# A change to a kernel

A Trainium2 kernel in raw Bass. Each change is traced through the code before it is run; then its result is given, and at the end why.

## The inputs

The reference program's inputs, by name, type and shape:

~~~text
x: float32 [2, 64, 64, 256]
L0_conv_Wq: float32 [256, 256]
L0_conv_Wk: float32 [256, 256]
L0_conv_Wv1: float32 [256, 256]
L0_conv_Wv2: float32 [256, 256]
L0_conv_Wo: float32 [256, 256]
L0_conv_ln_agg_g: float32 [256]
L0_conv_ln_agg_b: float32 [256]
L0_conv_W1: float32 [256, 512]
L0_conv_b1: float32 [512]
L0_conv_W2: float32 [512, 256]
L0_conv_b2: float32 [256]
L0_conv_ln_out_g: float32 [256]
L0_conv_ln_out_b: float32 [256]
L1_conv_mh_in_w: float32 [1160, 256]
L1_conv_mh_conv_w: float32 [640, 1, 4]
L1_conv_mh_conv_b: float32 [640]
L1_conv_mh_dt_bias: float32 [8]
L1_conv_mh_A_log: float32 [8]
L1_conv_mh_D: float32 [8]
L1_conv_mh_norm_w: float32 [512]
L1_conv_mh_out_w: float32 [256, 512]
L1_conv_mv_in_w: float32 [1160, 256]
L1_conv_mv_conv_w: float32 [640, 1, 4]
L1_conv_mv_conv_b: float32 [640]
L1_conv_mv_dt_bias: float32 [8]
L1_conv_mv_A_log: float32 [8]
L1_conv_mv_D: float32 [8]
L1_conv_mv_norm_w: float32 [512]
L1_conv_mv_out_w: float32 [256, 512]
L1_conv_fc_w: float32 [256, 1024]
L1_conv_fc_b: float32 [256]
~~~

## The kernel

This version passes the check below. Parts that the changes do not touch are left out, as marked.

~~~python
from contextlib import ExitStack
import concourse.bass as bass
from concourse import mybir
F32 = mybir.dt.float32
F32R = mybir.dt.float32r
ALU = mybir.AluOpType
ACT = mybir.ActivationFunctionType
AX_X = mybir.AxisListType.X
P = 128
BANK = 512
B, N, E = 2, 64, 256
H = 8
DK = E // H
PAIRS = H // 2
TOK = B * N * N
KT = E // P
F = 2 * E
FT = F // P
STRIPS = 4
STRIP_D = DK // STRIPS
SPLIT = (("hi", "hi"), ("lo", "hi"), ("hi", "lo"))
# ... lines 22 to 33 left out
CHUNK = 512
TT = CHUNK // P
SEQS = CHUNK // L
NCHUNK = TOK // CHUNK
A_LOG_MAX = 80.0
def need(eng, sem, value):
    if isinstance(value, int) and value <= 0:
        return
    eng.wait_ge(sem, value)
def need_apart(eng, passed, *waits):
    for sem, value in waits:
        need(eng, sem, value)
    eng.sem_inc(passed, 1)
class Tools:
    def __init__(self, nc, ctx, tag):
        self.nc, self.ctx, self.tag = nc, ctx, tag
    def sb(self, name, shape, dt=F32):
        return self.ctx.enter_context(self.nc.sbuf_tensor(f"{self.tag}_{name}", shape, dt))
    def banks(self, n=8):
        return [self.ctx.enter_context(self.nc.psum_tensor(f"{self.tag}_bank{i}", [P, BANK], F32)) for i in range(n)]
    def sem(self, name):
        return self.nc.alloc_semaphore(name=f"{self.tag}_{name}")
class Chain:
    def __init__(self, eng, sem, base=0):
        self.eng, self.sem, self.base, self.n = eng, sem, base, 0
# ... lines 59 to 65 left out
    def link(self, ins):
        self.mark(ins)
        self.wait()
# ... lines 69 to 73 left out
def block_attention(nc, x, W, qk_dram, v_dram, out_dram):
# ... lines 75 to 90 left out
    with ExitStack() as ctx:
        t_ = Tools(nc, ctx, "att")
        sb, sem = t_.sb, t_.sem
        bank = t_.banks(NB)
        X_ = [ctx.enter_context(nc.psum_tensor(f"att_x{u}", [P, BANK], F32)) for u in range(2)]
        v2ps = ctx.enter_context(nc.psum_tensor("att_v2ps", [P, 3 * BANK], F32))
# ... lines 97 to 105 left out
            wqk_ = {n: e_.sb(f"wqk_{n}", [P, 2, KT, E], F32R) for n in ("hi", "lo")}
            qk = [e_.sb(f"qk{u}", [P, 4, CHUNK]) for u in range(2)]
        att = [sb("att0", [P, B * N, N])]
# ... lines 109 to 114 left out
            wv_ = {n: e_.sb(f"wv_{n}", [P, KT, 2 * E], F32R) for n in ("hi", "lo")}
            xT = {n: [e_.sb(f"xT{u}_{n}", [P, KT, CHUNK], F32R) for u in range(2)] for n in ("hi", "lo")}
# ... lines 117 to 129 left out
        qk_w_loaded, v_w_loaded, w_split = sem("qk_w_loaded"), sem("v_w_loaded"), sem("w_split")
# ... lines 131 to 143 left out
        part = [v2ps[:, u * BANK:(u + 1) * BANK] for u in range(3)]
# ... lines 145 to 167 left out
        def _(sp):
# ... lines 169 to 177 left out
            def load_k(n, c):
                need(sp, scored, n * NG + (c - 1) * (KL // LB))
                for b in range(B):
                    for h2 in range(2):
                        lo = (2 * b + h2) * DK
# ... lines 183 to 189 left out
            def load_v1(c, half):
                for h2 in range(2):
                    sp.dma_start(v1[half][h2 * N:(h2 + 1) * N, :, :],
                                 v1_dram[c // 2, c % 2, h2][:, half * (N // 2):(half + 1) * (N // 2)])\
                        .then_inc(v1_loaded[half], 16)
            def store(c, e):
                pr, b = c // 2, c % 2
                sp.wait_ge(o_copied, c * N + (e + 1) * EB)
                rows = out_dram[pr * 2 * DK:(pr + 1) * 2 * DK, b * N * N + e * EB * N:b * N * N + (e + 1) * EB * N]
                for d8 in range(STRIP_D):
                    sp.dma_start(rows.rearrange("(x d) (i j) -> d x i j", d=STRIP_D, i=EB)[d8],
                                 ev[e % 2][d8:P:16, :, d8 * N:(d8 + 1) * N]).then_inc(o_stored[e % 2], 16)
# ... lines 202 to 260 left out
        PIECES = [(lo, min(lo + BANK // N, DD)) for lo in range(0, DD, BANK // N)]
# ... lines 262 to 273 left out
        def _(pool):
# ... lines 275 to 279 left out
            def norm(n, k):
                pool.wait_ge(inverted, n * NK + k + 1)
                v = raw[:, k * JK:(k + 1) * JK, :, :]
                pool.tensor_tensor(v, v, rinv[:, k * JK:(k + 1) * JK, :].unsqueeze(3).broadcast_to((P, JK, 2, N)),
                                   ALU.mult).then_inc(normed, 1)
            for t in range(XN):
                for e in range(2):
                    pool.wait_ge(qk_by[e], 2 * t + 2)
                pool.dma_start(qk_out[:, :, t * CHUNK:(t + 1) * CHUNK], qk[t % 2][:, :, :]).then_inc(qk_stored[t % 2], 16)
# ... lines 289 to 305 left out
        def _(dve):
# ... lines 307 to 311 left out
            def invert(n, k):
                js = slice(k * JK, (k + 1) * JK)
                dve.wait_ge(exped, n * NK + k + 1)
                if n == 0 or k >= SUMS_BY_ACT:
                    dve.tensor_reduce(rsum[:, js, :], raw[:, js, :, :], AX_X, ALU.add).then_inc(summed, 1)
# ... lines 317 to 322 left out
            def split_w(n):
                src, loaded, parts = ((wqk[:, :, :, :], qk_w_loaded, wqk_),
                                      (wv[:, :, :, :].rearrange("p k v n -> p k (v n)"), v_w_loaded, wv_))[n]
                hi, lo = (parts[h][:] for h in ("hi", "lo"))
                dve.wait_ge(loaded, 32)
                dve.tensor_copy(hi, src).then_inc(w_split, 1)
                dve.wait_ge(w_split, 2 * n + 1)
                dve.tensor_tensor(lo, src, hi, ALU.subtract).then_inc(w_split, 1)
            def xT_lo(u):
                if u < 2 * XN:
                    for k in range(KT):
                        dve.wait_ge(xT_hi_ready, 2 * u + k + 1)
                        dve.tensor_tensor(xT["lo"][u % 2][:, k, :], T_[u // XN][k], xT["hi"][u % 2][:, k, :],
                                          ALU.subtract).then_inc(xT_lo_ready, 1)
# ... lines 337 to 387 left out
        def _(pe):
# ... lines 389 to 417 left out
            def row(c, i):
# ... lines 419 to 453 left out
            def project_v(v, tile):
# ... lines 455 to 457 left out
                if v == 0:
                    pe.wait_ge(w_split, 4)
# ... lines 460 to 468 left out
            pe.wait_ge(w_split, 2)
# ... lines 470 to 484 left out
            for t in range(PAIRS * STEPS):
# ... lines 486 to 489 left out
                for i in (0, 1):
                    row(t // (N // 2), t % (N // 2) * 2 + i)
# ... lines 492 to 497 left out
        def _(act):
            act.wait_ge(w_zeroed, 2)
            def copy_scores(n, g):
# ... lines 501 to 503 left out
                act.activation(raw[:, :, :, g * LB:(g + 1) * LB],
                               X_[g % 2][:, :].rearrange("p (l h j) -> p j h l", l=LB, h=2), ACT.Copy, scale=-SCALE)\
                    .then_inc(s_copied, 1)
            def exps(n, j0, j1):
                for j in range(j0, j1):
                    if j % JK == 0:
                        act.wait_ge(least_found, n * NK + j // JK + 1)
                    for h in range(2):
                        a = raw[:, j, h, :]
                        if n == 0 or j >= SUMS_BY_ACT * JK:
                            ins = act.activation(a, a, ACT.Exp, scale=-1.0, bias=least[:, j, h:h + 1])
                        else:
                            ins = act.activation(a, a, ACT.Exp, scale=-1.0, bias=least[:, j, h:h + 1],
# ... lines 517 to 519 left out
            def copy_att(n, g):
# ... lines 521 to 524 left out
                act.activation(att[n % 2][:, :, g * JB:(g + 1) * JB],
                               X_[g % 2][:, :].rearrange("p (j m) -> p m j", j=JB), ACT.Copy).then_inc(t_copied, 1)
            def turn_v2_of_pool(c):
                act.wait_ge(v2_loaded, c * 32 + 32)
                need(act, av_by_pool, (c - 1) * (N // 2))
                act.activation(v2sb[c % 2][:, :, :], v2raw[:, DD:], ACT.Copy).then_inc(v2_in_sb, 1)
            def turn_v2(c, i):
# ... lines 532 to 537 left out
                lo, hi = PIECES[i]
                act.activation(v2d[:, lo:hi], v2raw[:, lo:hi], ACT.Copy).then_inc(v2_in_ps, 1)
            def build(c, k):
                half = k // 4
                if k % 4 == 0:
                    act.wait_ge(v1_loaded[half], c * 32 + 32)
                need(act, i_done, (c * 8 + k - 1) * WB)
                for h2 in range(2):
                    r = slice(h2 * N, (h2 + 1) * N)
                    act.activation(w[k % 2][r, :, :, h2 * 16:h2 * 16 + STRIP_D],
                                   v1[half][r, (k % 4) * WB:(k % 4 + 1) * WB, :]
                                   .rearrange("p i (s d) -> p i s d", s=STRIPS), ACT.Copy).then_inc(w_built, 1)
            def evict(c, i):
# ... lines 551 to 554 left out
                act.activation(ev[e % 2][:, i % EB, :], bank[(c * N + i) % NB][:, :], ACT.Copy).then_inc(o_copied, 1)
# ... lines 556 to 559 left out
            def xT_hi(u):
                if u < 2 * XN:
# ... lines 562 to 565 left out
                    for k in range(KT):
                        act.wait_ge(transposed, 2 * u + k + 1)
                        act.activation(xT["hi"][u % 2][:, k, :], T_[u // XN][k], ACT.Copy).then_inc(xT_hi_ready, 1)
            def evict_qk(t, m):
# ... lines 570 to 572 left out
                act.activation(qk[t % 2][:, m, :], Q_[(4 * t + m) % 6], ACT.Copy).then_inc(qk_by[0], 1)
            def evict_v(v, tile):
# ... lines 575 to 577 left out
                act.activation(vs[v % 2][:, tile, :], bank[(TT * v + tile) % NB][:, :], ACT.Copy).then_inc(v_by[0], 1)
# ... lines 579 to 622 left out
class Carried:
    def __init__(self, nc, ctx):
        t_ = Tools(nc, ctx, "dt")
        n = TOK // P
        self.win_hi = [t_.sb(f"win_hi{d}", [P, KT, DT0], F32R) for d in range(2)]
        self.win_lo = [t_.sb(f"win_lo{d}", [P, KT, DT0], F32R) for d in range(2)]
# ... lines 629 to 632 left out
def per_head(v, n):
    return v[:, :].unsqueeze(1).broadcast_to((P, n, NH))
def block_mlp(nc, x, attn_dram, W, x1, mamba, carried):
    with ExitStack() as ctx:
        t_ = Tools(nc, ctx, "mlp")
        sb, sem = t_.sb, t_.sem
        bank = t_.banks()
        WO_, HID_, OUT_ = bank[0:2], bank[2:6], bank[6:8]
        ORDER = (2, 3, 0, 1)
        HN = TOK // P // 2
        ident = sb("ident", [P, P])
        wo, w1, w2 = sb("wo", [P, KT, E]), sb("w1", [P, KT, F]), sb("w2", [P, FT, E])
        b1 = sb("b1", [P, FT])
        row = {n: sb(n, [P, E]) for n in ("g1", "be1", "b2", "g2", "be2")}
        eps = sb("eps", [P, 1])
        att = [sb(f"att{u}", [P, KT, CHUNK]) for u in range(2)]
# ... lines 649 to 656 stand in the diff
        std = [sb(f"std{n}", [P, TT]) for n in range(2)]
        rstd = [sb(f"rstd{n}", [P, TT]) for n in range(2)]
        wdt = sb("wdt", [P, KT, 32])
        x1T, raw_rows = sb("x1T", [P, KT, CHUNK]), sb("raw_rows", [P, P])
        win = sb("win", [P, KT, DT0])
        raw, dt, step_, dtb, nega = carried.raw, carried.dt, carried.step, carried.dtb, carried.nega
        ident_set, w_loaded, eps_set = sem("ident_set"), sem("w_loaded"), sem("eps_set")
        wo_loaded, rows_loaded = sem("wo_loaded"), sem("rows_loaded")
        in_loaded = [sem(f"in_loaded{u}") for u in range(2)]
# ... lines 666 to 672 stand in the diff
        o_stored = [sem(f"o_stored{u}") for u in range(2)]
        wdt_zeroed, wdt_loaded, win_loaded, win_split, dtw_loaded = (sem("wdt_zeroed"), sem("wdt_loaded"), sem("win_loaded"),
                                                                     sem("win_split"), sem("dtw_loaded"))
        x1_turned, x1T_copied, rows_done, rows_copied = (sem("x1_turned"), sem("x1T_copied"), sem("rows_done"),
                                                         sem("rows_copied"))
        raw_done, raw_copied = sem("raw_done"), sem("raw_copied")
# ... lines 679 to 688 stand in the diff
            def load(c, u):
# ... lines 690 to 695 stand in the diff
                sp.wait_ge(o_ready, c + 1)
                sp.dma_start(rows_out[c], o[u][:, :, :]).then_inc(o_stored[u], 16)
            def load_win(d):
                need(sp, win_split, 2 * KT * d)
                sp.dma_start(win[:, :, :], mamba[d]["in_wT"][:, 0:DT0].rearrange("(k p) n -> p k n", p=P))\
                    .then_inc(win_loaded, 16)
            sp.dma_start(wo[:, :, :], W["Wo"].rearrange("(k p) n -> p k n", p=P)).then_inc(wo_loaded, 16)
            load(0, 0)
            for n, name in (("g1", "ln_agg_g"), ("be1", "ln_agg_b"), ("b2", "b2"), ("g2", "ln_out_g"),
                            ("be2", "ln_out_b")):
                sp.dma_start(row[n][:, :], W[name].partition_broadcast(P)).then_inc(rows_loaded, 16)
            sp.dma_start(b1[:, :], W["b1"]).then_inc(rows_loaded, 16)
            load(1, 1)
            sp.dma_start(w1[:, :, :], W["W1"].rearrange("(k p) n -> p k n", p=P)).then_inc(w_loaded, 16)
            sp.dma_start(w2[:, :, :], W["W2"].rearrange("(k p) n -> p k n", p=P)).then_inc(w_loaded, 16)
            sp.wait_ge(wdt_zeroed, 1)
            for d in range(2):
                sp.dma_start(wdt[:, :, d * NH:(d + 1) * NH], mamba[d]["in_wT"][:, DT0:].rearrange("(k p) n -> p k n", p=P))\
                    .then_inc(wdt_loaded, 16)
                sp.dma_start(dtb[d][:, :], mamba[d]["dt_bias"].partition_broadcast(P)).then_inc(dtw_loaded, 16)
                sp.dma_start(nega[d][:, :], mamba[d]["A_log"].partition_broadcast(P)).then_inc(dtw_loaded, 16)
            for c in range(NCHUNK):
                load(c + 2, c % 2)
# ... lines 719 to 725 stand in the diff
        @block.gpsimd
        def _(pool):
# ... lines 728 to 753 stand in the diff
                if c >= NCHUNK:
                    return
                pe.wait_ge(h_ready, c + 1)
                for k in range(KT):
                    for t in range(TT):
                        mm = pe.transpose(WO_[k][:, t * P:(t + 1) * P], h[u][:, t, k * P:(k + 1) * P], ident[:, :])
                    mm.then_inc(h_turned, 1)
            def turn_x1(c):
                if c < 0:
                    return
                pe.wait_ge(o_ready, c + 1)
                pe.wait_ge(hid_ready, FT * min(c + 2, NCHUNK))
                need(pe, rows_copied, c)
                need(pe, raw_copied, 2 * c)
                for k in range(KT):
                    for t in range(TT):
                        mm = pe.transpose(HID_[k][:, t * P:(t + 1) * P], o[c % 2][:, t, k * P:(k + 1) * P], ident[:, :])
                    mm.then_inc(x1_turned, 1)
            def rows_of_dt(c):
# ... lines 773 to 777 left out
                for k in range(KT):
                    for t in range(TT):
                        mm = pe.matmul(HID_[0][t * 32:(t + 1) * 32, 0:P], wdt[:, k, :], x1T[:, k, t * P:(t + 1) * P],
                                       start=(k == 0), stop=(k == KT - 1))
                mm.then_inc(rows_done, 1)
            def turn_rows(c):
                if c < 0:
                    return
# ... lines 786 to 820 stand in the diff
                turn_x1(c - 2)
                mlp(c, c % 2)
            for c in (NCHUNK - 2, NCHUNK - 1):
                turn_x1(c)
                rows_of_dt(c)
                turn_rows(c)
# ... lines 827 to 840 stand in the diff
                need(act, rows_done, c)
                for k in range(KT):
                    act.wait_ge(x1_turned, 2 * c + k + 1)
                    act.activation(x1T[:, k, :], HID_[k][:, :], ACT.Copy).then_inc(x1T_copied, 1)
            def copy_rows(c):
                if c < 0:
# ... lines 847 to 849 left out
                act.activation(raw_rows[:, :], HID_[0][:, 0:P], ACT.Copy).then_inc(rows_copied, 1)
            def copy_raw(c):
# ... lines 852 to 854 left out
                for d in range(2):
                    act.activation(raw[d][:, c * TT:(c + 1) * TT, :],
                                   HID_[1][:, 0:P].rearrange("p (t h) -> p t h", t=TT)[:, :, d * NH:(d + 1) * NH],
                                   ACT.Copy).then_inc(raw_copied, 1)
            def relu(c, u):
# ... lines 860 to 865 stand in the diff
                    if i == 1:
# ... lines 867 to 875 stand in the diff
                    copy_hT(c + 1, 1 - c % 2)
                root(1, c)
                if c == 4:
                    act.wait_ge(nega_chain, 2)
                    for d in range(2):
# ... lines 881 to 890 left out
            for c in (NCHUNK - 2, NCHUNK - 1):
                copy_x1T(c)
                copy_rows(c)
                copy_raw(c)
            act.wait_ge(prod_ready, 1)
            act.activation(step_["u"][:, 0:HN, :], step_["u"][:, 0:HN, :], ACT.Exp)
# ... lines 897 to 904 stand in the diff
                chain.mark(ins)
                need_apart(dve, passed, (f_chain if n == 0 else b_chain, chain.value()))
                for t in range(TT):
                    ins = dve.bn_aggr(mv[n][:, t, :], stats[n][:, t, :])
                ins.then_inc(moments[n], 1)
                dve.wait_ge(moments[n], c + 1)
                dve.wait_ge(rooted[n], c + 1)
                chain.link(dve.reciprocal(rstd[n][:, :], std[n][:, :]))
                for t in range(TT):
# ... lines 914 to 925 stand in the diff
                    dve.tensor_tensor(h[u][:, s, :], WO_[half][:, :].rearrange("p (t e) -> p t e", t=2),
# ... lines 927 to 942 stand in the diff
                layer_norm(1, c, chain, hb[u], o[u], row["g2"], row["be2"], o_ready)
            def softplus(c):
                s = {n: v[:, 0:HN, :] for n, v in step_.items()}
                if c == 3:
                    dve.wait_ge(dtw_loaded, 64)
                    for d in range(2):
                        dve.tensor_scalar(nega[d][:, :], nega[d][:, :], A_LOG_MAX, None, ALU.min).then_inc(nega_chain, 1)
                if c == 6:
                    dve.wait_ge(nega_chain, 4)
                    for d in range(2):
                        dve.tensor_scalar(nega[d][:, :], nega[d][:, :], -1.0, None, ALU.mult).then_inc(nega_chain, 1)
                if c == 10:
                    dve.wait_ge(raw_copied, NCHUNK)
                    dve.tensor_tensor(s["x"], raw[0][:, 0:HN, :], per_head(dtb[0], HN), ALU.add).then_inc(dt_chain, 1)
                    dve.wait_ge(dt_chain, 1)
                    dve.scalar_tensor_tensor(out=s["e"], in0=s["x"], scalar=-1.0, in1=s["x"],
                                             op0=ALU.mult, op1=ALU.max).then_inc(x_ready, 1)
                if c == 12:
                    dve.wait_ge(e_ready, 1)
                    dve.tensor_scalar(s["u"], s["e"], 1.0, None, ALU.add).then_inc(dt_chain, 1)
                    dve.wait_ge(dt_chain, 2)
                    dve.scalar_tensor_tensor(out=s["d"], in0=s["u"], scalar=-1.0, in1=s["e"],
                                             op0=ALU.add, op1=ALU.subtract).then_inc(u_ready, 1)
                if c == 14:
                    dve.wait_ge(u_ready, 1)
                    dve.wait_ge(r_ready, 1)
                    dve.tensor_tensor(s["d"], s["d"], s["r"], ALU.mult).then_inc(dt_chain, 1)
                    dve.wait_ge(dt_chain, 3)
                    dve.tensor_tensor(s["lnu"], s["lnu"], s["d"], ALU.subtract).then_inc(dt_chain, 1)
                    dve.wait_ge(dt_chain, 4)
                    dve.scalar_tensor_tensor(out=dt[0][:, 0:HN, :], in0=s["x"], scalar=0.0, in1=s["lnu"],
                                             op0=ALU.max, op1=ALU.add).then_inc(dt_chain, 1)
                    dve.wait_ge(dt_chain, 5)
# ... lines 976 to 981 stand in the diff
                back(c, c % 2)
                softplus(c)
def block_mamba(nc, W2, x1, out, prev, carried, dt_dram):
    with ExitStack() as ctx:
        t_ = Tools(nc, ctx, "mb")
        sb, sem = t_.sb, t_.sem
# ... lines 988 to 995 left out
        ALL = 2 * NCHUNK
        DT_LINKS = 4
# ... lines 998 to 1001 left out
        win_hi, win_lo = carried.win_hi, carried.win_lo
        raw, dtt, step_of_dt, dtb, nega = carried.raw, carried.dt, carried.step, carried.dtb, carried.nega
        wf = [sb(f"wf{d}", [P, CT, E]) for d in range(2)]
        cw, cb = [[sb(f"{n}{d}", shape) for d in range(2)] for n, shape in (("cw", [P, GR, TAPS]), ("cb", [P, GR]))]
        dskip, normw = [[sb(f"{n}{d}", [P, CT]) for d in range(2)] for n in ("dskip", "normw")]
        bias = sb("bias", [P, E])
# ... lines 1008 to 1010 left out
        xT_hi, xT_lo = sb("xT_hi", [P, KT, CHUNK], F32R), sb("xT_lo", [P, KT, CHUNK], F32R)
        cv = sb("cv", [P, GR, CHUNK])
        xc = [sb(f"xc{u}", [P, CT, CHUNK]) for u in range(2)]
        zs = [sb(f"zs{u}", [P, CT, CHUNK]) for u in range(2)]
        bc = sb("bc", [DS, 2, CHUNK])
# ... lines 1016 to 1019 left out
        y = sb("y", [P, CT, CHUNK])
        ssr = sb("ssr", [P, CHUNK])
# ... lines 1022 to 1026 left out
        const_set, w_loaded, out_w_loaded = sem("const_set"), sem("w_loaded"), sem("out_w_loaded")
# ... lines 1028 to 1035 left out
        in_loaded = [sem(f"in_loaded{u}") for u in range(2)]
# ... lines 1037 to 1049 left out
        PARTS = [(0, HN, NT, -1), (1, 0, NT, 6)]
# ... lines 1051 to 1055 left out
        X_GROUP = [i for i, g in enumerate(GROUPS) if g[0] == "x"]
        Z_GROUP = [i for i, g in enumerate(GROUPS) if g[0] == "z"]
        XTOK_BANK = (1, 2, 0, 1)
        def way(c):
            return c // NCHUNK
        def io_value(c):
            n = c // 2 + 1
            rows_only = min(n, NCHUNK // 2)
# ... lines 1064 to 1069 left out
        def _(sp):
            def move(name, c, tile, to_dram, done):
# ... lines 1072 to 1075 left out
                for b in range(B):
                    for q in range(2):
                        a = tile[q * L:(q + 1) * L, 2 * b:2 * b + 2, :]
                        d = grid[name][b, q, :, c - NCHUNK]
                        sp.dma_start(*((d, a) if to_dram else (a, d))).then_inc(done, 16)
            def load_x1(c):
                if c < ALL:
                    need(sp, turned, 2 * (c - 1))
                    move("x", c, xin[c % 2], False, in_loaded[c % 2])
            def load_prev(c):
                if NCHUNK <= c < ALL:
                    if c == NCHUNK:
                        for u in range(2):
                            sp.wait_ge(o_stored[u], NCHUNK // 2 * 16)
                    sp.wait_ge(out_read, TT * (c - 1))
                    move("p", c, pv[c % 2], False, pv_loaded[c % 2])
            def load_decay(c):
                if c < ALL:
                    need(sp, scanned, PAIR * c)
                    for q in range(2):
                        src = dt_dram[way(c)].rearrange("(g q n) -> g q n", g=4, q=2)[c % NCHUNK // 4, q]
# ... lines 1097 to 1105 left out
            for d, w in enumerate(W2):
                sp.dma_start(cw[d][:], w["conv_w"]).then_inc(w_loaded, 16)
                sp.dma_start(cb[d][:], w["conv_b"]).then_inc(w_loaded, 16)
            for d, w in enumerate(W2):
# ... lines 1110 to 1113 left out
                if d == 0:
                    load_x1(1)
                    sp.dma_start(bias[:, :], w["fc_b"].partition_broadcast(P)).then_inc(out_w_loaded, 16)
# ... lines 1117 to 1123 left out
            for k in range(ALL + 1):
# ... lines 1125 to 1130 left out
                for n, (d, n0, n1, first) in enumerate(PARTS):
# ... lines 1132 to 1145 left out
        def _(pool):
# ... lines 1147 to 1158 left out
            def inject(c):
                if c in (NCHUNK // 2, NCHUNK):
                    pool.wait_ge(dt_ready, c // (NCHUNK // 2))
                for p in range(PAIR):
                    pool.tensor_tensor(inj[:, p], diag[:, :].unsqueeze(1).broadcast_to((P, NH, L)),
# ... lines 1164 to 1178 left out
        def _(pe):
# ... lines 1180 to 1194 left out
            def turn_decay(n, b):
                _, n0, n1, _ = PARTS[n]
# ... lines 1197 to 1201 left out
            def turn_x1(c):
                pe.wait_ge(in_loaded[c % 2], io_value(c))
# ... lines 1204 to 1323 left out
        def _(act):
            def copy_x1(c):
                need(act, proj_done, NG * c)
                for k in range(KT):
                    act.wait_ge(turned, 2 * c + k + 1)
                    act.activation(xT_hi[:, k, :], PR_[(2, 0)[k]][:, :], ACT.Copy).then_inc(xT_copied, 1)
# ... lines 1330 to 1340 left out
            def silu_bc(c):
                act.wait_ge(conv_done, GR * c + 1)
                need(act, g_done, c)
                for n in range(2):
                    r = slice(n * DS, (n + 1) * DS)
                    act.activation(bc[:, n, :], cv[r, CT, :], ACT.Silu, bias=cb[way(c)][r, CT:CT + 1]).then_inc(bc_silued, 1)
            def silu_x(c, m):
                need(act, y_read, 4 * (c - 1))
                act.wait_ge(conv_done, GR * c + m + 2)
                act.activation(xc[c % 2][:, m, :], cv[:, m, :], ACT.Silu, bias=cb[way(c)][:, m:m + 1]).then_inc(x_silued, 1)
            def copy_xtok(c):
                need(act, y_done, 4 * c)
                for p in range(PAIR):
                    act.wait_ge(xtok_done, PAIR * c + p + 1)
                    act.activation(xtok[:, p, :], PR_[XTOK_BANK[p]][:, :], ACT.Copy).then_inc(xtok_copied, 1)
            def square(c, half):
                act.wait_ge(gated, 2 * c + half + 1)
                s = slice(2 * half, 2 * half + 2)
                act.activation(zs[c % 2][:, s, :], y[:, s, :], ACT.Square).then_inc(squared, 1)
            def copy_sums(c):
                act.wait_ge(ss_done, c + 1)
                need(act, col_done, c)
                act.activation(ssr[:, :], PR_[1][:, :], ACT.Copy).then_inc(ss_copied, 1)
            def exp_negative(n):
                _, n0, n1, _ = PARTS[n]
# ... lines 1366 to 1368 left out
            def log_and_inverse(n):
                _, n0, n1, _ = PARTS[n]
# ... lines 1371 to 1375 left out
            def decay_of(n):
                _, n0, n1, _ = PARTS[n]
                act.wait_ge(prod_ready, n + 1)
                act.activation(step_of_dt["u"][:, n0:n1, :], step_of_dt["u"][:, n0:n1, :], ACT.Exp).then_inc(dA_ready, 1)
            def copy_dAT(n, b):
                _, n0, n1, _ = PARTS[n]
# ... lines 1382 to 1390 left out
            act.wait_ge(w_loaded, 16 * 4)
# ... lines 1392 to 1426 left out
        def _(dve):
# ... lines 1428 to 1431 left out
            def scale_by_norm(d):
                dve.wait_ge(folded, d + 1)
                for m in range(CT):
                    dve.tensor_scalar(wf[d][:, m, :], (YA_, YB_)[d][m // 2][:, (m % 2) * E:(m % 2 + 1) * E],
                                      normw[d][:, m:m + 1], None, ALU.mult).then_inc(wf_ready, 1)
# ... lines 1437 to 1439 left out
            def parts_of(n):
                d, n0, n1, _ = PARTS[n]
                return d, n1 - n0, {name: t[:, n0:n1, :] for name, t in step_of_dt.items()}, slice(n0, n1)
            def dt_of_raw(n):
                d, count, s, r = parts_of(n)
                chain = Chain(dve, dt_chain, DT_LINKS * n)
# ... lines 1446 to 1448 left out
                dve.scalar_tensor_tensor(out=s["e"], in0=s["x"], scalar=-1.0, in1=s["x"],
                                         op0=ALU.mult, op1=ALU.max).then_inc(x_ready, 1)
            def one_plus(n):
                d, count, s, r = parts_of(n)
                chain = Chain(dve, dt_chain, DT_LINKS * n + 1)
                dve.wait_ge(e_ready, n + 1)
                chain.link(dve.tensor_scalar(s["u"], s["e"], 1.0, None, ALU.add))
                dve.scalar_tensor_tensor(out=s["d"], in0=s["u"], scalar=-1.0, in1=s["e"],
                                         op0=ALU.add, op1=ALU.subtract).then_inc(u_ready, 1)
            def softplus(n):
                d, count, s, r = parts_of(n)
                chain = Chain(dve, dt_chain, DT_LINKS * n + 2)
# ... lines 1461 to 1464 left out
                dve.scalar_tensor_tensor(out=dtt[d][:, r, :], in0=s["x"], scalar=0.0, in1=s["lnu"],
                                         op0=ALU.max, op1=ALU.add).then_inc(dt_ready, 1)
# ... lines 1467 to 1490 left out
            def scan(c, p):
# ... lines 1492 to 1495 left out
                dve.tensor_tensor_scan(S[:, p, :], dAb[:, p, :], inj[:, p].rearrange("p h t -> p (h t)"),
                                       0.0, ALU.mult, ALU.add).then_inc(scanned, 1)
# ... lines 1498 to 1504 left out
            def add_skip(c, half):
# ... lines 1506 to 1508 left out
                for q in range(2):
                    dve.wait_ge(y_done, 4 * c + 2 * half + q + 1)
                    for hp in range(2):
                        m = 2 * half + hp
                        pq = "p (a q t) -> p q a t"
                        ins = dve.scalar_tensor_tensor(
# ... lines 1515 to 1519 left out
            def gate(c, half):
                dve.wait_ge(y_read, 4 * c + 2 * half + 2)
                dve.wait_ge(z_silued, CT * c + 2 * half + 2)
                s = slice(2 * half, 2 * half + 2)
                dve.tensor_tensor(y[:, s, :], y[:, s, :], zs[c % 2][:, s, :], ALU.mult).then_inc(gated, 1)
            def mean_square(c):
                dve.wait_ge(col_done, c + 1)
                dve.tensor_scalar(ms[:, :], PR_[1][:, 0:TT], 1.0 / DI, EPS, ALU.mult, ALU.add).then_inc(col_read, 1)
            def scale_out(c, t):
                if t == 0:
                    if way(c):
                        dve.wait_ge(pv_loaded[c % 2], 64 * ((c - NCHUNK) // 2 + 1))
# ... lines 1532 to 1535 left out
                dve.scalar_tensor_tensor(out=ot[c % 2][:, t, :], in0=YA_[t // 2][:, (t % 2) * E:(t % 2 + 1) * E],
                                         scalar=rstd[:, t:t + 1], in1=pv[c % 2][:, t, :] if way(c) else bias[:, :],
                                         op0=ALU.mult, op1=ALU.add).then_inc(out_read, 1)
# ... lines 1539 to 1598 left out
def build(nc, T, out):
    def scratch(name, shape):
        return nc.dram_tensor(name, shape, F32, kind="Internal").ap()
# ... lines 1602 to 1613 left out
    with ExitStack() as ctx:
        carried = Carried(nc, ctx)
# ... lines 1616 to 1649 left out
~~~

## The check

Each version is built for the chip and then run in the instruction-level simulator with its race detector on. The run must end, and the outputs must be finite and agree with the reference within bounds. A version can fail by a data race, a semaphore race, a deadlock, NaN or inf, wrong values, a read of memory that it has not written, or a refusal by the build. The simulator fills memory that was never written with NaN and refuses most reads of bytes that still belong to an earlier tile. The race detector takes semaphore waits and drains, with what follows from them, as order. Queue order serves between TensorE's matmuls and transposes, except in the row-tile case below; on another engine it does not order a compute instruction's write after an earlier compute instruction's read, whatever the distance. It also counts as data races, when nothing orders them, two engines on one PSUM bank and 32-partition quadrant, reads included; two matmuls from different row tiles of one tiling mode into one bank and quadrant; and two Pool instructions in which different Q7 cores both read or both write the same 16 partitions, the cores being counted from each operand's start partition. A wait on an engine's compute instruction covers its earlier compute instructions. Most reads of SBUF or PSUM bytes last written under another tensor's name are refused, padding included.

## Change 1, to the kernel above

~~~diff
--- before.py
+++ after.py
@@ -649,8 +649,12 @@
         xin = [sb(f"xin{u}", [P, TT, E]) for u in range(2)]
         h = [sb(f"h{u}", [P, TT, E]) for u in range(2)]
         hb = [sb(f"hb{u}", [P, TT, E]) for u in range(2)]
-        hT = [sb(f"hT{u}", [P, KT, CHUNK]) for u in range(2)]
+        hT = {n: [sb(f"hT{u}_{n}", [P, KT, CHUNK], F32R) for u in range(2)] for n in ("hi", "lo")}
+        wo_, w1_, w2_ = [{n: sb(f"{w}_{n}", shape, F32R) for n in ("hi", "lo")}
+                         for w, shape in (("wo", [P, KT, E]), ("w1", [P, KT, F]), ("w2", [P, FT, E]))]
+        att_ = {n: sb(f"att_{n}", [P, KT, CHUNK], F32R) for n in ("hi", "lo")}
         hid = sb("hid", [P, FT, CHUNK])
+        hid_ = {n: sb(f"hid_{n}", [P, FT, CHUNK], F32R) for n in ("hi", "lo")}
         o = [sb(f"o{u}", [P, TT, E]) for u in range(2)]
         stats = [sb(f"stats{n}", [P, TT, 6]) for n in range(2)]
         mv = [sb(f"mv{n}", [P, TT, 2]) for n in range(2)]
@@ -666,7 +670,9 @@
         wo_done, added = sem("wo_done"), sem("added")
         moments, rooted = [sem(f"moments{n}") for n in range(2)], [sem(f"rooted{n}") for n in range(2)]
         f_chain, b_chain = sem("f_chain"), sem("b_chain")
-        h_ready, h_turned, hT_ready = sem("h_ready"), sem("h_turned"), sem("hT_ready")
+        h_ready, h_turned, hT_hi_ready, hT_lo_ready = sem("h_ready"), sem("h_turned"), sem("hT_hi_ready"), sem("hT_lo_ready")
+        w_split, att_hi_ready, att_lo_ready = sem("w_split"), sem("att_hi_ready"), sem("att_lo_ready")
+        hid_hi_ready, hid_lo_ready, o_gained = sem("hid_hi_ready"), sem("hid_lo_ready"), sem("o_gained")
         hid_done, hid_ready, w2_done, w2_added = sem("hid_done"), sem("hid_ready"), sem("w2_done"), sem("w2_added")
         o_ready, b2_added = sem("o_ready"), sem("b2_added")
         passed = sem("passed")
@@ -679,10 +685,12 @@
         nega_chain, dt_chain, x_ready, e_ready, u_ready = (sem("nega_chain"), sem("dt_chain"), sem("x_ready"),
                                                            sem("e_ready"), sem("u_ready"))
         ln_ready, r_ready, prod_ready = sem("ln_ready"), sem("r_ready"), sem("prod_ready")
-        LINKS = (4, 4)
+        LINKS = (4, 3)
         rows_in = x.rearrange("(c t p) e -> c p t e", t=TT, p=P)
         rows_out = x1.rearrange("(c t p) e -> c p t e", t=TT, p=P)
         attv = attn_dram.rearrange("(k p) t -> p k t", p=P)
+        def wide(v):
+            return v[:, :].unsqueeze(1).broadcast_to((P, TT, E))
         block = ctx.enter_context(nc.Block())
         @block.sync
         def _(sp):
@@ -690,6 +698,7 @@
                 if c >= NCHUNK:
                     return
                 need(sp, added, 2 * c - 2)
+                need(sp, att_lo_ready, c - 1)
                 sp.dma_start(att[u][:, :, :], attv[:, :, c * CHUNK:(c + 1) * CHUNK]).then_inc(in_loaded[u], 16)
                 sp.dma_start(xin[u][:, :, :], rows_in[c]).then_inc(in_loaded[u], 16)
             def store(c, u):
@@ -719,7 +728,7 @@
                 store(c, c % 2)
                 if c == 2:
                     load_win(0)
-                if c == 5:
+                if c == 8:
                     load_win(1)
             for u in range(2):
                 sp.wait_ge(o_stored[u], NCHUNK // 2 * 16)
@@ -728,26 +737,70 @@
             pool.memset(eps[:, :], EPS).then_inc(eps_set, 1)
             make_identity(pool, ident, ident_set)
             pool.memset(wdt[:, :, :], 0.0).then_inc(wdt_zeroed, 1)
-            for d in range(2):
+            def split_weights(n, w, parts):
+                pool.tensor_copy(parts["hi"][:, :, :], w[:, :, :]).then_inc(w_split, 1)
+                pool.wait_ge(w_split, 2 * n + 1)
+                pool.tensor_tensor(parts["lo"][:, :, :], w[:, :, :], parts["hi"][:, :, :], ALU.subtract).then_inc(w_split, 1)
+            def att_lo(c):
+                if c < NCHUNK:
+                    pool.wait_ge(att_hi_ready, c + 1)
+                    need(pool, wo_done, 2 * c)
+                    pool.tensor_tensor(att_["lo"][:, :, :], att[c % 2][:, :, :], att_["hi"][:, :, :], ALU.subtract)\
+                        .then_inc(att_lo_ready, 1)
+            def hid_lo(c):
+                need(pool, w2_done, 2 * c)
+                for i, m in enumerate(ORDER):
+                    pool.wait_ge(hid_ready, FT * c + i + 1)
+                    pool.tensor_tensor(hid_["lo"][:, m, :], hid[:, m, :], hid_["hi"][:, m, :], ALU.subtract)\
+                        .then_inc(hid_lo_ready, 1)
+            def add_be2(c):
+                pool.wait_ge(o_gained, c + 1)
+                pool.tensor_tensor(o[c % 2][:, :, :], o[c % 2][:, :, :], wide(row["be2"]), ALU.add).then_inc(o_ready, 1)
+            def add_b2(c):
+                if c < NCHUNK:
+                    pool.wait_ge(h_ready, c + 1)
+                    need(pool, o_gained, c - 1)
+                    pool.tensor_tensor(hb[c % 2][:, :, :], h[c % 2][:, :, :], wide(row["b2"]), ALU.add).then_inc(b2_added, 1)
+            def win_hi(d):
                 pool.wait_ge(win_loaded, 16 * d + 16)
                 for k in range(KT):
                     pool.tensor_copy(carried.win_hi[d][:, k], win[:, k]).then_inc(win_split, 1)
+            def win_lo(d, k):
                 pool.wait_ge(win_split, 2 * KT * d + KT)
-                for k in range(KT):
-                    pool.tensor_tensor(carried.win_lo[d][:, k], win[:, k], carried.win_hi[d][:, k], ALU.subtract)\
-                        .then_inc(win_split, 1)
-                pool.wait_ge(win_split, 2 * KT * d + 2 * KT)
+                pool.tensor_tensor(carried.win_lo[d][:, k], win[:, k], carried.win_hi[d][:, k], ALU.subtract)\
+                    .then_inc(win_split, 1)
+            pool.wait_ge(wo_loaded, 16)
+            split_weights(0, wo, wo_)
+            att_lo(0)
+            pool.wait_ge(w_loaded, 32)
+            split_weights(1, w1, w1_)
+            att_lo(1)
+            split_weights(2, w2, w2_)
+            pool.wait_ge(rows_loaded, 16 * 6)
+            add_b2(0)
+            for c in range(NCHUNK):
+                att_lo(c + 2)
+                hid_lo(c)
+                if c > 0:
+                    add_be2(c - 1)
+                add_b2(c + 1)
+                for d in range(2):
+                    if c == 4 + 6 * d:
+                        win_hi(d)
+                    if c in (5 + 6 * d, 6 + 6 * d):
+                        win_lo(d, c - 5 - 6 * d)
+            add_be2(NCHUNK - 1)
         @block.tensor
         def _(pe):
             pe.wait_ge(ident_set, 2)
-            pe.wait_ge(wo_loaded, 16)
+            pe.wait_ge(w_split, 2)
             def times_wo(c, u):
-                pe.wait_ge(in_loaded[u], (c // 2) * 32 + 32)
-                need(pe, hT_ready, 2 * c)
+                pe.wait_ge(att_lo_ready, c + 1)
+                need(pe, hT_lo_ready, 2 * c)
                 for t in range(TT):
-                    for k in range(KT):
-                        mm = pe.matmul(WO_[t // 2][:, (t % 2) * E:(t % 2 + 1) * E], att[u][:, k, t * P:(t + 1) * P],
-                                       wo[:, k, :], start=(k == 0), stop=(k == KT - 1))
+                    for n, (k, xn, wn) in enumerate([(k, xn, wn) for k in range(KT) for xn, wn in SPLIT]):
+                        mm = pe.matmul(WO_[t // 2][:, (t % 2) * E:(t % 2 + 1) * E], att_[xn][:, k, t * P:(t + 1) * P],
+                                       wo_[wn][:, k, :], start=(n == 0), stop=(n == 3 * KT - 1))
                     if t % 2:
                         mm.then_inc(wo_done, 1)
             def turn_h(c, u):
@@ -786,35 +839,43 @@
                 pe.wait_ge(rows_copied, c + 1)
                 pe.transpose(HID_[1][:, 0:P], raw_rows[:, :], ident[:, :]).then_inc(raw_done, 1)
             def mlp(c, u):
-                pe.wait_ge(hT_ready, 2 * c + 2)
+                pe.wait_ge(hT_lo_ready, 2 * c + 2)
                 for i, m in enumerate(ORDER):
                     need(pe, hid_ready, FT * (c - 1) + i + 1)
                     if c >= 2 and m == 0:
                         pe.wait_ge(rows_copied, c - 1)
                     if c >= 2 and m == 1:
                         pe.wait_ge(raw_copied, 2 * (c - 1))
-                    for k in range(KT):
-                        mm = pe.matmul(HID_[m][:, :], w1[:, k, m * P:(m + 1) * P], hT[u][:, k, :],
-                                       start=(k == 0), stop=(k == KT - 1))
+                    for n, (k, xn, wn) in enumerate([(k, xn, wn) for k in range(KT) for xn, wn in SPLIT]):
+                        mm = pe.matmul(HID_[m][:, :], w1_[wn][:, k, m * P:(m + 1) * P], hT[xn][u][:, k, :],
+                                       start=(n == 0), stop=(n == 3 * KT - 1))
                     mm.then_inc(hid_done, 1)
                     if i == 0:
                         rows_of_dt(c - 2)
                     if i == 1:
                         turn_rows(c - 2)
                 need(pe, w2_added, 2 * c)
-                for t in range(TT):
-                    for i, k in enumerate(ORDER):
-                        if t == 0:
-                            pe.wait_ge(hid_ready, FT * c + i + 1)
-                        mm = pe.matmul(OUT_[t // 2][:, (t % 2) * E:(t % 2 + 1) * E], hid[:, k, t * P:(t + 1) * P],
-                                       w2[:, k, :], start=(i == 0), stop=(i == FT - 1))
-                    if t % 2:
-                        mm.then_inc(w2_done, 1)
-                    if t == 2:
-                        turn_h(c + 1, 1 - u)
+                times_w2(c, 0, "hi")
+                times_w2(c, 2, "hi")
+                times_w2(c, 0, "lo")
+                times_w2(c, 1, "hi")
+                times_w2(c, 1, "lo").then_inc(w2_done, 1)
+                times_w2(c, 2, "lo")
+                turn_h(c + 1, 1 - u)
+                times_w2(c, 3, "hi")
+                times_w2(c, 3, "lo").then_inc(w2_done, 1)
+            def times_w2(c, t, part):
+                for i, k in enumerate(ORDER):
+                    if t == 0:
+                        pe.wait_ge(hid_hi_ready if part == "hi" else hid_lo_ready, FT * c + i + 1)
+                    for wn in ("hi", "lo") if part == "hi" else ("hi",):
+                        mm = pe.matmul(OUT_[t // 2][:, (t % 2) * E:(t % 2 + 1) * E], hid_[part][:, k, t * P:(t + 1) * P],
+                                       w2_[wn][:, k, :], start=(part == "hi" and i == 0 and wn == "hi"),
+                                       stop=(part == "lo" and i == FT - 1))
+                return mm
             times_wo(0, 0)
             turn_h(0, 0)
-            pe.wait_ge(w_loaded, 32)
+            pe.wait_ge(w_split, 6)
             for c in range(NCHUNK):
                 if c + 1 < NCHUNK:
                     times_wo(c + 1, 1 - c % 2)
@@ -827,14 +888,18 @@
         @block.scalar
         def _(act):
             act.wait_ge(eps_set, 1)
-            act.wait_ge(rows_loaded, 16 * 6)
+            def att_hi(c):
+                if c < NCHUNK:
+                    act.wait_ge(in_loaded[c % 2], (c // 2) * 32 + 32)
+                    need(act, wo_done, 2 * c)
+                    act.activation(att_["hi"][:, :, :], att[c % 2][:, :, :], ACT.Copy).then_inc(att_hi_ready, 1)
             def root(n, c):
                 act.wait_ge(moments[n], c + 1)
                 act.activation(std[n][:, :], mv[n][:, :, 1], ACT.Sqrt, bias=eps[:, :]).then_inc(rooted[n], 1)
             def copy_hT(c, u):
                 for k in range(KT):
                     act.wait_ge(h_turned, 2 * c + k + 1)
-                    act.activation(hT[u][:, k, :], WO_[k][:, :], ACT.Copy).then_inc(hT_ready, 1)
+                    act.activation(hT["hi"][u][:, k, :], WO_[k][:, :], ACT.Copy).then_inc(hT_hi_ready, 1)
             def copy_x1T(c):
                 if c < 0:
                     return
@@ -860,6 +925,7 @@
                 need(act, w2_done, 2 * c)
                 for i, m in enumerate(ORDER):
                     act.wait_ge(hid_done, FT * c + i + 1)
+                    act.activation(hid_["hi"][:, m, :], HID_[m][:, :], ACT.Relu, bias=b1[:, m:m + 1]).then_inc(hid_hi_ready, 1)
                     act.activation(hid[:, m, :], HID_[m][:, :], ACT.Relu, bias=b1[:, m:m + 1]).then_inc(hid_ready, 1)
                     if i == 0:
                         copy_rows(c - 2)
@@ -867,9 +933,13 @@
                         copy_raw(c - 2)
                         if c + 1 < NCHUNK:
                             root(0, c + 1)
+            att_hi(0)
+            att_hi(1)
+            act.wait_ge(rows_loaded, 16 * 6)
             root(0, 0)
             copy_hT(0, 0)
             for c in range(NCHUNK):
+                att_hi(c + 2)
                 copy_x1T(c - 2)
                 relu(c, c % 2)
                 if c + 1 < NCHUNK:
@@ -897,8 +967,6 @@
         @block.vector
         def _(dve):
             dve.wait_ge(rows_loaded, 16 * 6)
-            def wide(v):
-                return v[:, :].unsqueeze(1).broadcast_to((P, TT, E))
             def layer_norm(n, c, chain, v, out, gain, bias, done):
                 for t in range(TT):
                     ins = dve.bn_stats(stats[n][:, t, :], v[:, t, :])
@@ -914,12 +982,17 @@
                     ins = dve.tensor_scalar(out[:, t, :], v[:, t, :], mv[n][:, t, 0:1], rstd[n][:, t:t + 1],
                                             ALU.subtract, ALU.mult)
                 chain.link(ins)
-                chain.link(dve.tensor_tensor(out[:, :, :], out[:, :, :], wide(gain), ALU.mult))
+                gained = dve.tensor_tensor(out[:, :, :], out[:, :, :], wide(gain), ALU.mult)
+                if n == 1:
+                    gained.then_inc(o_gained, 1)
+                    return
+                chain.link(gained)
                 dve.tensor_tensor(out[:, :, :], out[:, :, :], wide(bias), ALU.add).then_inc(done, 1)
             def front(c, u):
                 chain = Chain(dve, f_chain, c * LINKS[0])
                 dve.wait_ge(in_loaded[u], (c // 2) * 32 + 32)
                 need(dve, h_turned, 2 * c - 2)
+                need(dve, b2_added, c - 1)
                 for half in range(2):
                     dve.wait_ge(wo_done, 2 * c + half + 1)
                     s = slice(2 * half, 2 * half + 2)
@@ -927,16 +1000,22 @@
                                       xin[u][:, s, :], ALU.add).then_inc(added, 1)
                 dve.wait_ge(added, 2 * c + 2)
                 layer_norm(0, c, chain, h[u], h[u], row["g1"], row["be1"], h_ready)
-                dve.wait_ge(h_ready, c + 1)
+            def low_of_hT(c, u):
+                if c < NCHUNK:
+                    for k in range(KT):
+                        dve.wait_ge(hT_hi_ready, 2 * c + k + 1)
+                        dve.tensor_tensor(hT["lo"][u][:, k, :], WO_[k][:, :], hT["hi"][u][:, k, :], ALU.subtract)\
+                            .then_inc(hT_lo_ready, 1)
             def back(c, u):
                 chain = Chain(dve, b_chain, c * LINKS[1])
-                dve.tensor_tensor(hb[u][:, :, :], h[u][:, :, :], wide(row["b2"]), ALU.add).then_inc(b2_added, 1)
                 dve.wait_ge(b2_added, c + 1)
                 for half in range(2):
                     dve.wait_ge(w2_done, 2 * c + half + 1)
                     s = slice(2 * half, 2 * half + 2)
                     dve.tensor_tensor(hb[u][:, s, :], OUT_[half][:, :].rearrange("p (t e) -> p t e", t=2),
                                       hb[u][:, s, :], ALU.add).then_inc(w2_added, 1)
+                    if half == 0:
+                        low_of_hT(c + 1, 1 - u)
                 dve.wait_ge(w2_added, 2 * c + 2)
                 need(dve, o_stored[u], (c // 2) * 16)
                 need(dve, x1_turned, 2 * (c - 1))
@@ -976,6 +1055,7 @@
                     dve.wait_ge(nega_chain, 6)
                     dve.tensor_tensor(s["u"], dt[0][:, 0:HN, :], per_head(nega[0], HN), ALU.mult).then_inc(prod_ready, 1)
             front(0, 0)
+            low_of_hT(0, 0)
             for c in range(NCHUNK):
                 if c + 1 < NCHUNK:
                     front(c + 1, 1 - c % 2)
~~~

### Trace

1. The diff, hunk by hunk.
 - Tiles: `hT` becomes hi/lo F32R pairs; `wo_`, `w1_`, `w2_`, `att_` and `hid_` are new F32R pairs.
 - Semaphores: `hT_ready` is split in two; `w_split`, `att_hi_ready`, `att_lo_ready`, `hid_hi_ready`, `hid_lo_ready` and `o_gained` are new.
 - `LINKS` goes from (4, 4) to (4, 3), and `wide` moves outward.
 - SP: `load` also waits on `att_lo_ready`; `load_win(1)` moves from c == 5 to c == 8.
 - Pool: weight splits, `att_lo`, `hid_lo`, `add_be2`, `add_b2`, and the win split spread over chunks.
 - PE: `times_wo`, `mlp` and the new `times_w2` use three products; banks WO_, HID_, OUT_.
 - ACT: `att_hi`, two Relu evictions per HID_ bank, `copy_hT` into hi.
 - DVE: `layer_norm(1)` stops at the gain; `low_of_hT` is new; the `b2` addition leaves for Pool.

2. Space. Bytes per partition added: hT 8192, weight pairs 20480, `att_` 8192, `hid_` 16384, together 53248. The printed mlp tiles after the change come to about 141000 bytes if DT0 is 1152, and `Carried` has left-out lines. The full total cannot be formed; nothing printed puts it over the roughly 208 KiB usable.

3. Operand legality. Pool's new instructions read and write `att`, `att_`, `hid`, `hid_`, `o`, `hb`, `h`, the weights and rows, all from `sb`, so none is in PSUM. `low_of_hT` on DVE has one PSUM input, `WO_[k]`, and one SBUF input, within the Trainium skill's PSUM limit of one PSUM tensor input per VectorE instruction. Outputs in F32R land in SBUF. Closed.

4. PSUM groups in `times_w2`. Call order: t0 hi, t2 hi, t0 lo, t1 hi, t1 lo, t2 lo, `turn_h`, t3 hi, t3 lo. `OUT_[0]` sees t0 hi, t0 lo, t1 hi, t1 lo; `OUT_[1]` sees t2 hi, t2 lo, t3 hi, t3 lo. Does a `start` clear bits under an open group? The Trainium skill (PSUM) states that a first matmul clears the bits of the whole bank in its quadrants. t1's start comes after t0's last matmul, and t3's after t2's. The partial sums survive. In `times_wo` each t finishes before the next starts. Closed.

5. WO_ readers. Could ACT and DVE read one bank together? DVE waits `hT_hi_ready >= 2c+k+1`, which follows ACT's read of bank k; ACT may then be in bank k+1. PE refills after `need(pe, hT_lo_ready, 2 * c)`: for c=1 that is 2, both low copies of chunk 0. Closed.

6. Chain count. For n == 1 the links are the `mark` on bn_stats, the reciprocal and the normalisation: 3. The gain now increments `o_gained` instead. For n == 0 there are 4. (4, 3) agrees.

7. `hid` reuse. Relu(c) has `need(act, w2_done, 2 * c)`; the last lo matmuls of c-1 waited on `hid_lo_ready`, so Pool's reads of `hid` are covered. HID_ reuse waits on `hid_ready`, incremented by the second Relu. Closed.

8. Prologue on the queues. SP issues load(0, 0) and load(1, 1). ACT runs `att_hi(0)`, giving att_hi_ready=1. Pool splits `wo` (w_split=2), then `att_lo(0)`, att_lo_ready=1. PE runs `times_wo(0, 0)`, wo_done=2. That releases `att_hi(1)` and `att_lo(1)`, att_lo_ready=2. Pool finishes w_split=6. DVE `front(0, 0)` with ACT `root(0, 0)` gives h_ready=1, and `add_b2(0)` follows. `turn_h(0)`, `copy_hT(0, 0)` and `low_of_hT(0, 0)` give hT_lo_ready=2. No cycle here.

9. Trip c=0. SP: `load(2, 0)` needs added 2 and att_lo_ready 1, both met; then `store(0, 0)` stands at `sp.wait_ge(o_ready, c + 1)`, that is o_ready >= 1. PE `times_wo(1, 1)` gives wo_done=4. ACT `att_hi(2)` proceeds (in_loaded[0]=64), then relu(0). Pool: `att_lo(2)`, `hid_lo(0)`, no `add_be2` because `if c > 0` is false, then `add_b2(1)` after h_ready=2. DVE front(1) obtains its root from relu(0) at i == 1. `times_w2` runs, and `turn_h(1)` has h_ready=2. DVE back(0) adds the first half, does `low_of_hT(1)` after ACT's `copy_hT(1)`, adds the second half, and `layer_norm(1, 0)` ends with o_gained=1. `o_ready` is still 0, since DVE returns before `done`.

10. Who raises o_ready to 1? Only `add_be2` carries `.then_inc(o_ready, 1)` in the printed code, and `layer_norm` with n == 1 leaves at `return`. `add_be2(0)` is issued in Pool's trip c=1, after `att_lo(c + 2)` = `att_lo(3)` and `hid_lo(1)`.

11. Can `att_lo(3)` go? It has `pool.wait_ge(att_hi_ready, c + 1)` = 4. The fourth increment is `att_hi(3)`, in ACT's trip c=1, which waits `in_loaded[1] >= (3 // 2) * 32 + 32` = 64. load(1, 1) gave 32; the other 32 come from `load(3, 1)`. In SP's loop, `load(c + 2, c % 2)` precedes `store(c, c % 2)`, so load(3, 1) belongs to trip c=1 and stands behind store(0, 0) in the same instruction stream.

12. Is there another way around? The only loads ahead of store(0, 0) are 0, 1 and 2. SP's wait blocks its own stream, and Pool cannot pass its wait at att_lo(3) to reach add_be2(0). The cycle is store(0) → o_ready 1 → add_be2(0) → att_lo(3) → att_hi(3) → load(3) → store(0). NCHUNK is 8192/512 = 16, so `if c < NCHUNK` does not skip att_lo(3). Nothing about timing opens this.

13. Remaining places. `add_b2` needs o_gained c-1 before overwriting `hb`, and `front` needs b2_added c-1 before overwriting `h`. `win` reuse: load_win(1) waits win_split 2*KT = 4, which Pool reaches at c=6, while SP issues it after trip 8. These orders are sound, but the last is never reached.

14. Weighing. The accesses traced up to the stall are ordered, and no printed operand is refused. The cycle of step 12 is certain on every schedule, in the second chunk: SP waits for o_ready, Pool for att_hi_ready, ACT for in_loaded[1]. The forecast is a deadlock.

Verdict before the run: it deadlocks (chance of passing: 3 in 100).

### Result

The version deadlocked.

~~~text
DeadlockException: Deadlock detected!
simulate(): machine quiescent with 47 timeline(s) still parked — deadlock:
  core 0 I-11150: parked on SemWait { wait: SyncWait { sync_type: semaphore, id: 129, ant_name: Some("mlp_o_ready"), wait_mode: sem_ge_imm, wait_value: Some(1), wait_reg: None }, receive_overhead_ns: 0 }
  core 0 I-11280: parked on SemWait { wait: SyncWait { sync_type: semaphore, id: 120, ant_name: Some("mlp_att_hi_ready"), wait_mode: sem_ge_imm, wait_value: Some(4), wait_reg: None }, receive_overhead_ns: 8 }
  core 0 I-11753: parked on SemWait { wait: SyncWait { sync_type: semaphore, id: 122, ant_name: Some("mlp_hid_hi_ready"), wait_mode: sem_ge_imm, wait_value: Some(5), wait_reg: None }, receive_overhead_ns: 29 }
~~~

## Trying a fix

Step 12 found this cycle: SP waits for `mlp_o_ready` 1, Pool for `mlp_att_hi_ready` 4, PE for `mlp_hid_hi_ready` 5, chunk 1's first. A repair must issue `add_be2(c - 1)` before `att_lo(c + 2)`; moving it keeps the loads and the split work on Pool.

~~~diff
--- before.py
+++ after.py
@@ -780,8 +780,8 @@
             add_b2(0)
             for c in range(NCHUNK):
+                if c > 0:
+                    add_be2(c - 1)
                 att_lo(c + 2)
                 hid_lo(c)
-                if c > 0:
-                    add_be2(c - 1)
                 add_b2(c + 1)
                 for d in range(2):
~~~

`add_be2(0)` now waits only for `o_gained` 1, which `back(0)` supplies from Pool's trip 0. Then `store(0, 0)` and `load(3, 1)` can follow, and later trips repeat the order. The last chunk keeps its own `add_be2`. Tiles, increments and totals are unchanged. The new wait before `hid_lo(c)` closes no cycle, because `back(c - 1)` needs only earlier Pool work. A race or a wrong value beyond the stall remains possible. Chance of passing: 85 in 100.

The patched version passed the check.

The run confirms that the deadlock is gone and that nothing behind it fails this check; the patched version was not run on a chip. The patch cures the fault: it breaks the link from `add_be2(0)` to `att_lo(3)`. It gives up Pool's freedom to start `hid_lo(c)` before `o_gained` reaches c only in the last two chunks, where `att_lo(c + 2)` is skipped. Issuing `add_be2(c)` after `add_b2(c + 1)` would also break the cycle. The try said that a repair must put `add_be2(c - 1)` before `att_lo(c + 2)`, which is too strict: issuing `load(3, 1)` ahead of `store(0, 0)` would break this cycle too, since that load waits only for `added` 4 and `att_lo_ready` 2. The loads stand on SP's queue, not on Pool's. The PE wait that the try listed comes from the message, not from step 12, and it is not part of the cycle: PE waits for `relu(1)`, which stands behind `att_hi(3)` on ACT.

## Why change 1 failed

The code and the printed waits show the deciding rule: each engine's stream stops at an unmet wait, so whatever stands ahead of a semaphore's increment on its queue becomes a condition of that increment.

Before the change, DVE raised `o_ready` without waiting for chunk 3, so the same store order was harmless.

A chip would hang too: the Trainium skill's page on debugging hangs names unsatisfiable semaphore waits as a cause (not run).

The trace in hindsight. The forecast of a deadlock was right. Steps 10 to 12 decided it. The ACT wait that the trace named is not among the three printed lines. Step 13 puts `load_win(1)` after trip 8, where the code issues it in trip 8, behind that trip's store; the verdict does not rest on this.

Step 2 leaned on a guess, "if DT0 is 1152", and on the left-out lines of `Carried`; the version ran in the simulator, so its space doubt is settled. The ordering and accumulation claims of steps 4 to 7 and 13 are not fully tested by a run that stops in the second chunk, but the patched version keeps those lines and passed.

To carry over. When a change moves the producer of a semaphore to another engine's queue, or to a later place on its own, list what stands ahead of it there, and follow those waits back to the queue that waits on that semaphore; here a store ahead of a later chunk's load closed the cycle.
